# A change to a kernel

A Trainium2 kernel in raw Bass. Each change is traced through the code before it is run; then its result is given, and at the end why.

## The inputs

From the reference program:

~~~python
kernel_name = 'mk_flamingo_gated_d1_seqx_r8_4bc8f0'
~~~

The reference program's inputs, by name, type and shape:

~~~text
x: float32 [32, 64, 512]
ctx_4096: float32 [32, 64, 512]
g_xattn: float32 [1]
g_ffn: float32 [1]
L0_xattn_Wq: float32 [512, 64]
L0_xattn_Wk: float32 [512, 64]
L0_xattn_Wv: float32 [512, 64]
L0_xattn_Wo: float32 [64, 512]
L0_xattn_bo: float32 [64]
L0_xattn_g: float32 [1, 64, 1]
L0_ffn_gate_qweight: int32 [64, 1376]
L0_ffn_gate_scales: float16 [4, 1376]
L0_ffn_gate_zeros: int32 [4, 172]
L0_ffn_up_qweight: int32 [64, 1376]
L0_ffn_up_scales: float16 [4, 1376]
L0_ffn_up_zeros: int32 [4, 172]
L0_ffn_down_qweight: int32 [172, 512]
L0_ffn_down_scales: float16 [11, 512]
L0_ffn_down_zeros: int32 [11, 64]
~~~

## The kernel

This version passes the check below. Parts that the changes do not touch are left out, as marked.

~~~python
from contextlib import ExitStack
import concourse.bass as bass
from concourse import mybir
F32, F32R, BF16, F16, I32 = (mybir.dt.float32, mybir.dt.float32r, mybir.dt.bfloat16, mybir.dt.float16,
                             mybir.dt.int32)
ALU = mybir.AluOpType
ACT = mybir.ActivationFunctionType
AX = mybir.AxisListType
P = 128
BATCH, C, N = 32, 64, 512
HEADS, DH = 8, 64
O = HEADS * DH
OT = O // P
NT = N // P
PAIRS = BATCH // 2
EPS = 1e-5
INTER, GROUP, PACK = 1376, 128, 8
GH = N // GROUP
IT = (INTER + P - 1) // P
ROWS = BATCH * C
CHUNK = 512
CHUNKS = ROWS // CHUNK
TPC = CHUNK // P
# ... lines 24 to 29 stand in the diff
assert IT == DOWNS * (PAIRS // 2 - 2 - GH) + 3
ZW = 16
ZROWS = GH * INTER // PACK // ZW
ZWD = 22
# ... lines 34 to 53 stand in the diff
    count = [0]
    def tt(out, a, b, op):
        ins = pool.tensor_tensor(out, a, b, op)
        count[0] += 1
        if count[0] <= 7:
            ins.then_inc(step, 1)
            pool.wait_ge(step, before + count[0])
# ... lines 61 to 69 left out
def layer(nc, x, ctx, g_xattn, wq, wk, wv, wo, bo, g, matrices, g_ffn, out, xall, stats2, ident, w_gu, d_int,
          ek, ekT, xT_hi, xT_lo, scale_T):
    with ExitStack() as st:
        def sb(name, shape, dt=F32):
            return st.enter_context(nc.sbuf_tensor(name, shape, dt))
        def sem(name):
            return st.enter_context(nc.semaphore(name))
# ... lines 77 to 85 left out
        bo_col, gate_col, g_col, tanh_col, tanh_ffn = (
# ... lines 87 to 101 left out
        d_scale_T = sb("d_scale_T", [P, NJ, IT])
        with ExitStack() as attention_only:
            def at(name, shape, dt=F32):
                return attention_only.enter_context(nc.sbuf_tensor(name, shape, dt))
# ... lines 106 to 135 left out
            nibble = at("nibble", [P, 1], I32)
            zero_words = at("zero_words", [P, ZWD], I32)
            zero_ints = at("zero_ints", [P, ZWD, PACK], I32)
# ... lines 139 to 151 stand in the diff
        small = [st.enter_context(nc.psum_tensor(f"small{i}", [P, 512], F32)) for i in range(2)]
        k_pairs = [k_pair, act_pair]
        drain_ring = [k_pair[:, 0, :], k_pair[:, 1, :], act_pair[:, 0, :], act_pair[:, 1, :]]
        wq_ps, wk_ps, wo_ps = act_pair[:, 0, :], act_pair[:, 1, :], small[0][:, :]
        f_ps = [small[0][:, :], small[1][:, :]]
        z_bank = drain_ring
        gu_bank = [dve_pair[:, 0, :], dve_pair[:, 1, :], small[0][:, :]]
        wq_in, wk_in, wvo_in, small_in = (sem(n) for n in ("wq_in", "wk_in", "wvo_in", "small_in"))
        pool_consts, dve_consts = sem("pool_consts"), sem("dve_consts")
        weights_T, wT_ready, fold_mm, fold_ready = (sem(n) for n in ("weights_T", "wT_ready", "fold_mm", "fold_ready"))
        gate_parts = sem("gate_parts")
        wT_hi_ready, wT_lo_ready = sem("wT_hi_ready"), sem("wT_lo_ready")
        rden_step, norm_step, ss_bounded, bn2_done, yn_ready, rn_mm = (
            sem(n) for n in ("rden_step", "norm_step", "ss_bounded", "bn2_done", "yn_ready", "rn_mm"))
        loaded = [sem("loaded_even"), sem("loaded_odd")]
# ... lines 167 to 169 left out
        t_mm, k_mm, q_mm, kt_mm, b_mm = (sem(n) for n in ("t_mm", "k_mm", "q_mm", "kt_mm", "b_mm"))
        t_max, k_max, k_exp, kt_evac, q_exp, q_norm = (
            sem(n) for n in ("t_max", "k_max", "k_exp", "kt_evac", "q_exp", "q_norm"))
        d_mm, a_mm, m_mm, qmaxT_mm, ct_mm, f_mm, ss_mm = (
            sem(n) for n in ("d_mm", "a_mm", "m_mm", "qmaxT_mm", "ct_mm", "f_mm", "ss_mm"))
        d_evac, a_evac, m_evac, qmaxT_evac, ct_evac, y_evac, ss_evac = (
            sem(n) for n in ("d_evac", "a_evac", "m_evac", "qmaxT_evac", "ct_evac", "y_evac", "ss_evac"))
        kinv_ready, rden_ready, rn_ready, x1_done = (
            sem(n) for n in ("kinv_ready", "rden_ready", "rn_ready", "x1_done"))
        den_spread, rden_gathered, ss_spread, rn_gathered = (
            sem(n) for n in ("den_spread", "rden_gathered", "ss_spread", "rn_gathered"))
        scales_in, s_cast, sT_mm, sT_ready = sem("scales_in"), sem("s_cast"), sem("sT_mm"), sem("sT_ready")
        ln2_step, xn2_ready, xT_mm, xT_hi_ready, xT_lo_ready = (
            sem(n) for n in ("ln2_step", "xn2_ready", "xT_mm", "xT_hi_ready", "xT_lo_ready"))
        zeros_in, packed_in = sem("zeros_in"), sem("packed_in")
# ... lines 185 to 213 stand in the diff
        def half(b):
            return slice(b * C, (b + 1) * C)
        def masks_made(eng):
            eng.wait_ge(pool_consts, POOL_CONSTS)
            eng.wait_ge(dve_consts, DVE_CONSTS)
        def square_denominators(eng, grp):
            eng.dma_start(den_sq[32 * grp:32 * grp + 32, :],
                          den[32 * grp:32 * grp + 4, :].rearrange("h (k m) -> h k m", m=C)).then_inc(den_spread, 16)
        def gather_reciprocals(eng, b, part):
            rows = b * C + part * HEADS
            eng.dma_start(rden_rows[rows:rows + HEADS, :].bitcast(F32).rearrange("r (k m) -> r k m", m=C),
                          rden_parts[half(b), part, :].bitcast(F32)).then_inc(rden_gathered, 16)
        def load_weight_twice(eng, w, dst, done):
            for twice in range(2):
                eng.dma_start(dst[:, :, twice, :], w.rearrange("(t p) c -> p t c", p=P)).then_inc(done, 16)
        @block.sync
        def _(sp):
# ... lines 231 to 257 left out
            def load_weights(p, kind, k, count):
                qweight = matrices[kind][0]
                cols = qweight.shape[1]
                rows = width(k) if kind == 2 and isinstance(k, int) else P
# ... lines 262 to 272 left out
            def step(p, par, project, combine, residual, following=None, more=True):
                if combine:
                    r = p - 1
                    sp.wait_ge(d_evac, r + 1)
                    for grp in range(4 if project else 2):
                        square_denominators(sp, grp)
                    sp.wait_ge(rden_ready, r + 1)
                    for b in range(2 if project else 1):
                        for part in range(2):
                            gather_reciprocals(sp, b, part)
                if residual:
                    r2 = p - 2
                    sp.wait_ge(ss_evac, r2 + 1)
                    for b in range(2):
                        sp.dma_start(ss_sq[half(b), :],
                                     ss_rows[b::32, :].rearrange("q (k m) -> q k m", m=8)).then_inc(ss_spread, 16)
                if residual:
                    sp.wait_ge(rn_ready, 2 * r2 + 2)
                    for part in range(2):
                        sp.dma_start(rn_rows[2 * part:2 * part + 2, :].bitcast(F32).rearrange("b (k m) -> b k m", m=8),
                                     rn_parts[:, part, :].bitcast(F32)).then_inc(rn_gathered, 16)
                if project and more:
                    sp.wait_ge(ct_mm, p + 1)
                    load(p + 2, par)
                if following:
                    load_weights(p + 1, *following)
# ... lines 299 to 306 left out
            step(2 * GH + 1, 1, True, True, True, following=(2, 0, 2))
            with sp.Fori(GH + 1, PAIRS // 2 - 1) as i:
                step(2 * i, 0, True, True, True, following=(2, DOWNS * i - DOWNS * (GH + 1) + 2, 2))
                step(2 * i + 1, 1, True, True, True, following=(2, DOWNS * i - DOWNS * GH, 2))
            step(PAIRS - 2, 0, True, True, True, following=(2, IT - 1, 1), more=False)
            step(PAIRS - 1, 1, True, True, True, more=False)
            sp.wait_ge(w_int, PAIRS - 2)
# ... lines 314 to 319 stand in the diff
            with sp.Fori(0, PAIRS) as tile:
                sp.wait_ge(out_ready, tile + 1)
                sp.dma_start(out_rows[tile], xall[:, tile, :]).then_inc(stored, 16)
            sp.wait_ge(stored, 16 * PAIRS)
        @block.gpsimd
        def _(pool):
            made = [0]
            def then(ins):
                made[0] += 1
                ins.then_inc(pool_consts, 1)
# ... lines 330 to 352 left out
            def step(p, par, residual, following=True):
                if following:
                    ctx_low(p + 1, 1 - par)
                    if not (isinstance(p, int) and p == 0):
                        layernorm(p + 1)
                    x_low(p + 1, 1 - par)
                if residual:
                    inverse_norm(p - 2)
# ... lines 361 to 373 left out
            rows = head_of_row[:, :, :].rearrange("r t (e d) -> r t e d", e=2)
# ... lines 375 to 382 left out
            rows = batch_of_row[:, :].rearrange("r (b c) -> r b c", b=2)
# ... lines 384 to 401 left out
            def second_moments(part):
                first, count = ln2_parts[part]
                before, work = 11 * part, ln2_work[:, first:first + count, :]
                pool.wait_ge(bn2_done, first + count)
                moments(pool, stats2[:, first:first + count, :], work, inv_counts[:, :].unsqueeze(1).to_broadcast([P, count, 2]),
                        half_eps[:, :].unsqueeze(1).to_broadcast([P, count, 2]),
                        minus_half[:, 0:1].unsqueeze(1).to_broadcast([P, count, 1]), ln2_step, before).then_inc(ln2_step, 1)
                pool.wait_ge(ln2_step, before + 8)
                pool.tensor_scalar(work[..., 6:7], work[..., 7:8], XSCALE, None, ALU.mult).then_inc(ln2_step, 1)
                pool.wait_ge(ln2_step, before + 9)
                pool.tensor_tensor(work[..., 4:5], work[..., 0:1], work[..., 6:7], ALU.mult).then_inc(ln2_step, 1)
                pool.wait_ge(ln2_step, before + 10)
                pool.tensor_scalar(work[..., 5:6], work[..., 4:5], -1.0, None, ALU.mult).then_inc(ln2_step, 1)
                pool.wait_ge(ln2_step, before + 11)
            def ffn_normalised(k):
                if k >= 4:
# ... lines 418 to 438 stand in the diff
            step(PAIRS - 1, 1, True, False)
            pool.wait_ge(ct_mm, PAIRS)
            ffn_normalised(2)
            ffn_normalised(3)
            second_moments(1)
            ffn_normalised(4)
            ffn_normalised(5)
# ... lines 446 to 464 stand in the diff
        def _(act):
            load_weight_twice(act, wk, wk_sb, wk_in)
            load_weight_twice(act, wv, wv_sb, wvo_in)
            act.dma_start(wo_sb[:, :], wo).then_inc(wvo_in, 16)
            def ctx_high(p, i, par):
                act.wait_ge(loaded[par], 32 * (i + 1))
                act.activation(cs_hi[:, par, :], ctx_raw[:, par, :], ACT.Copy).then_inc(c_hi, 1)
            def x_high(p, par):
                act.wait_ge(xn_ready, p + 1)
                act.activation(xs_hi[:, par, :], xn[:, :], ACT.Copy).then_inc(x_hi, 1)
            ctx_high(0, 0, 0)
            act.wait_ge(weights_T, 1)
            act.activation(wqT_hi[:, :], wq_ps, ACT.Copy).then_inc(wT_hi_ready, 1)
            act.wait_ge(weights_T, 2)
            act.activation(wkT_hi[:, :], wk_ps, ACT.Copy, scale=-1.0).then_inc(wT_hi_ready, 1)
# ... lines 480 to 500 left out
            def step(p, i, par, project, combine, residual, last=False, drain=False):
                r = p - 1
                first = isinstance(p, int) and p == 0
                def k_exp_tile(t, b):
# ... lines 505 to 508 left out
                    act.activation(ek[:, b, t, :], k_pairs[t % 2][:, b, :], ACT.Exp, bias=kneg[:, b, t:t + 1],
                                   scale=-1.0, accum_out=ksum[:, k_slot(b, t):k_slot(b, t) + 1]).then_inc(k_exp, 1)
# ... lines 511 to 529 left out
                if drain and combine:
# ... lines 531 to 550 left out
                    act.activation(scale_T[:, 0:NJ, :], both[:, :, 0:2 * GH], ACT.Copy, scale=1.0 / XSCALE).then_inc(sT_ready, 1)
                    act.activation(d_scale_T[:, :, :], both[:, :, 2 * GH:], ACT.Copy).then_inc(sT_ready, 1)
                    act.activation(scale_T[:, NJ:IT - 1, :], rest[:, NJ:IT - 1, :], ACT.Copy,
                                   scale=1.0 / XSCALE).then_inc(sT_ready, 1)
                    last_w = width(IT - 1)
                    act.activation(scale_T[0:last_w, IT - 1, :], rest[0:last_w, IT - 1, :], ACT.Copy,
                                   scale=1.0 / XSCALE).then_inc(sT_ready, 1)
                    transposed(3)
# ... lines 559 to 567 stand in the diff
                if not last:
                    ctx_high(p + 1, i + par, 1 - par)
# ... lines 570 to 595 left out
                for t in range(NT):
# ... lines 597 to 600 left out
                    if t == 0:
                        act.wait_ge(ct_mm, p + 1)
                        act.activation(ctxT[:, :, :].rearrange("n t c -> n (t c)"), small[1][:, :],
                                       ACT.Copy).then_inc(ct_evac, 1)
            def transposed(k):
                act.wait_ge(xT_mm, k + 1)
                act.activation(xT_hi[:, :, k * P:(k + 1) * P], xT_bank(k).rearrange("k (g r) -> k g r", g=GH),
                               ACT.Copy).then_inc(xT_hi_ready, 1)
# ... lines 609 to 616 left out
            step(PAIRS - 1, PAIRS // 2 - 1, 1, True, True, True, last=True)
            step(PAIRS, PAIRS // 2, 0, False, True, True, drain=True)
# ... lines 619 to 661 stand in the diff
                act.wait_ge(xT_mm, k - 3)
# ... lines 663 to 696 stand in the diff
            pe.wait_ge(wq_in, 32)
            for t in range(OT):
                last = pe.transpose(wq_ps[:, t * P:(t + 1) * P], wq_sb[:, t, :, :].rearrange("p a c -> p (a c)"), ident[:, :])
# ... lines 700 to 708 left out
            def fold_weights():
                pe.wait_ge(wT_ready, 1)
                for h in range(HEADS):
                    rows = half(h % 2)
# ... lines 713 to 715 left out
            def scales_transposed():
                pe.wait_ge(s_cast, 2)
                for it in range(IT):
                    w = width(it)
                    rows = 2 * GH + (IT if it < NJ else 0)
                    first = it * (2 * GH + IT) if it < NJ else NJ * IT + it * 2 * GH
                    last = pe.transpose(drain_ring[3][0:w, first:first + rows], s_rows[0:rows, it * P:it * P + w],
                                        ident[0:rows, 0:rows])
                last.then_inc(sT_mm, 1)
            def ffn_input(k):
                if k == 3:
# ... lines 727 to 733 stand in the diff
                elif k >= 4:
                    pe.wait_ge(xT_lo_ready, k - 3)
                pe.wait_ge(xn2_ready, k + 1)
                for g in range(GH):
                    last = pe.transpose(xT_bank(k)[:, g * P:(g + 1) * P], xn2[k % 4][:, g * P:(g + 1) * P], ident[:, :])
                last.then_inc(xT_mm, 1)
            def last_output(t):
# ... lines 741 to 747 left out
                if t == OT - 1:
                    last.then_inc(f_mm, 1)
            def last_squared_norms():
                pe.wait_ge(y_evac, 2 * PAIRS)
                for q in range(4):
                    last = pe.matmul(small[1][32 * q:32 * q + 32, 0:P], batch_sum[:, :], ysq[:, q * P:(q + 1) * P],
                                     start=True, stop=True)
                last.then_inc(ss_mm, 1)
# ... lines 756 to 762 stand in the diff
            def step(p, i, par, project, combine, residual, drain=False):
                r = p - 1
# ... lines 765 to 1007 left out
                step(2 * i, i, 0, True, True, True)
                step(2 * i + 1, i, 1, True, True, True)
# ... lines 1010 to 1065 stand in the diff
                    ffn_input(5 + job // 2)
                if it == 0 and job == 4:
# ... lines 1068 to 1090 stand in the diff
        def _(dve):
            def layernorm_stats(p, i, par):
                dve.wait_ge(loaded[par], 32 * (i + 1))
                if not (isinstance(p, int) and p == 0):
                    dve.wait_ge(rstd_ready, p)
                dve.bn_stats(stats[:, :], xall[:, p, :]).then_inc(ln_stats, 1)
            def layernorm_apply(p):
# ... lines 1098 to 1100 left out
                dve.tensor_scalar(xn[:, :], xall[:, p, :], ln_work[:, 0:1], ln_work[:, 7:8], ALU.subtract,
                                  ALU.mult).then_inc(xn_ready, 1)
# ... lines 1103 to 1137 left out
            def less_zero(p, kind, k, count, part):
                rows, cols = weight_rows(kind, k), matrices[kind][0].shape[1]
# ... lines 1140 to 1152 left out
                ins = dve.tensor_tensor(out, packed[0:rows, piece].unsqueeze(1), zero[0:rows, piece].unsqueeze(1), ALU.subtract)
# ... lines 1154 to 1158 left out
            def normed_output(r2):
                dve.wait_ge(rn_mm, r2 + 1)
                dve.wait_ge(y_evac, 2 * (r2 + 1))
                bank = rn_bank(r2) if isinstance(r2, int) else small[0][:, :]
# ... lines 1163 to 1169 left out
            def ffn_low(k):
                cols = slice(k * P, (k + 1) * P)
                if k == 0:
                    dve.wait_ge(a_mm, PAIRS)
                dve.wait_ge(xT_hi_ready, k + 1)
                dve.tensor_tensor(xT_lo[:, :, cols], xT_bank(k).rearrange("k (g r) -> k g r", g=GH),
                                  xT_hi[:, :, cols], ALU.subtract).then_inc(xT_lo_ready, 1)
# ... lines 1177 to 1263 left out
            with dve.Fori(GH + 1, PAIRS // 2 - 1) as i:
                step(2 * i, i, 0, True, True, True, weights=(2, DOWNS * i - DOWNS * (GH + 1), 2))
                step(2 * i + 1, i, 1, True, True, True, weights=(2, DOWNS * i - DOWNS * (GH + 1) + 2, 2))
            step(PAIRS - 2, PAIRS // 2 - 1, 0, True, True, True, weights=(2, IT - 3, 2))
            step(PAIRS - 1, PAIRS // 2 - 1, 1, True, True, True, last=True, weights=(2, IT - 1, 1))
# ... lines 1269 to 1305 stand in the diff
                    ffn_low(4 + job // 2)
                if it == 0 and job == 5:
                    normed_output(PAIRS - 2)
                if it == 0 and job == 7:
                    attended(PAIRS - 2)
                if it == 1 and job == 7:
                    bound_norms(PAIRS - 1)
                if it == 3 and job == 4:
# ... lines 1314 to 1337 stand in the diff
        "L0_xattn_g", "L0_ffn_gate_qweight", "L0_ffn_gate_scales", "L0_ffn_gate_zeros", "L0_ffn_up_qweight",
        "L0_ffn_up_scales", "L0_ffn_up_zeros", "L0_ffn_down_qweight", "L0_ffn_down_scales", "L0_ffn_down_zeros"]
def build(nc, x, ctx, g_xattn, g_ffn, wq, wk, wv, wo, bo, g, gate_q, gate_s, gate_z, up_q, up_s, up_z, down_q, down_s,
          down_z, out):
    with ExitStack() as st:
        xall = st.enter_context(nc.sbuf_tensor("xall", [P, PAIRS, N], F32))
        stats2 = st.enter_context(nc.sbuf_tensor("stats2", [P, PAIRS, 6], F32))
        ident = st.enter_context(nc.sbuf_tensor("ident", [P, P], F32))
        w_gu = st.enter_context(nc.sbuf_tensor("w_gu", [P, 2, GH, INTER], BF16))
        d_int = st.enter_context(nc.sbuf_tensor("d_int", [P, IT, N], F32R))
        ek = st.enter_context(nc.sbuf_tensor("ek", [P, 2, OT, N], F32))
        ekT = st.enter_context(nc.sbuf_tensor("ekT", [P, NT, 2, O], F32))
        xT_hi, xT_lo = (t[:, :, :, :].rearrange("p a b c -> p (a b c)").bitcast(F16).rearrange("p (g r) -> p g r", g=GH)
                        for t in (ek, ekT))
        scale_T = st.enter_context(nc.sbuf_tensor("scale_T", [P, IT, 2 * GH], F32))
# ... lines 1353 to 1368 left out
~~~

## The check

Each version is built for the chip and then run in the instruction-level simulator with its race detector on. The run must end, and the outputs must be finite and agree with the reference within bounds. A version can fail by a data race, a semaphore race, a deadlock, NaN or inf, wrong values, a read of memory that it has not written, or a refusal by the build. The simulator fills memory that was never written with NaN and refuses most reads of bytes that still belong to an earlier tile. The race detector takes semaphore waits and drains, with what follows from them, as order. Queue order serves between TensorE's matmuls and transposes, except in the row-tile case below; on another engine it does not order a compute instruction's write after an earlier compute instruction's read, whatever the distance. It also counts as data races, when nothing orders them, two engines on one PSUM bank and 32-partition quadrant, reads included; two matmuls from different row tiles of one tiling mode into one bank and quadrant; and two Pool instructions in which different Q7 cores both read or both write the same 16 partitions, the cores being counted from each operand's start partition. A wait on an engine's compute instruction covers its earlier compute instructions. Most reads of SBUF or PSUM bytes last written under another tensor's name are refused, padding included.

## Change 1, to the kernel above

~~~diff
--- before.py
+++ after.py
@@ -24,6 +24,8 @@
 UNITS = IT * CHUNKS
 NJ = N // P
 XSCALE = 256.0
+LATE_UNITS = (1, 4, 5, 7, 8, 9, 11, 12)
+PLAIN = slice((NJ - 1) * P, NJ * P)
 HEAD_MASKS, POOL_CONSTS = 13, 25
 DVE_CONSTS = 6
 DOWNS = 4
@@ -34,20 +36,10 @@
 ZROWSD = IT * N // PACK // ZWD
 def width(it):
     return min(P, INTER - it * P)
-def on_vector(n, nt):
-    if n >= UNITS - 2:
-        return True
-    return nt == 0 and n % IT in (1, 2, 7, 8, 9, 10)
-def opened(n):
-    return n % IT == 0
-def sums_before(n, nt):
-    return ((m, s) for m in range(n + 1) for s in range(NJ) if m < n or s <= nt)
-def act_count(n, nt):
-    return sum(not on_vector(*u) for u in sums_before(n, nt))
-def dve_count(n, nt):
-    return sum(on_vector(*u) for u in sums_before(n, nt))
-def add_count(n, nt):
-    return sum(not on_vector(*u) and not opened(u[0]) for u in sums_before(n, nt))
+def adds_done(n, nt):
+    return 2 * (n - n // IT - 1) + nt + 1 if n % IT else 2 * (n - n // IT)
+def groups_done(n, job):
+    return 6 * n + job - (job > GH)
 def at_least(p, n):
     return not isinstance(p, int) or p >= n
 def moments(pool, stats, work, inv_counts, half_eps, minus_half, step, before):
@@ -139,13 +131,17 @@
             zero_plus = at("zero_plus", [P, ZWD * PACK], BF16)
         s_rows16 = zero[0:2 * GH + IT, 0:INTER].bitcast(F16)
         s_rows = packed[0:2 * GH + IT, :].bitcast(F32)
-        acc = sb("acc", [P, 3, 2, CHUNK])
+        acc = sb("acc", [P, 2, 2, CHUNK])
+        d_scale = sb("d_scale", [P, IT, P], F16)
         act_gate = sb("act_gate", [P, CHUNK])
         inter = sb("inter", [P, 2, CHUNK])
-        in_hi, in_lo = sb("in_hi", [P, 3, CHUNK], F32R), sb("in_lo", [P, 3, CHUNK], F32R)
-        y16 = sb("y16", [P, TPC, N], F16)
-        y_scaled = sb("y_scaled", [P, NJ, CHUNK])
-        yT = sb("yT", [P, 2, NJ, CHUNK])
+        in_hi, in_lo = sb("in_hi", [P, 2, CHUNK], F32R), sb("in_lo", [P, 2, CHUNK], F32R)
+        wd_hi, wd_lo = sb("wd_hi", [P, IT, P], F32R), sb("wd_lo", [P, IT, P], F32R)
+        ident16 = sb("ident16", [P, P], F16)
+        y_scaled = sb("y_scaled", [P, 2, CHUNK])
+        yT = sb("yT", [P, NJ - 1, CHUNK])
+        yT16 = sb("yT16", [P, NJ, CHUNK], F16)
+        wd = sb("wd", [P, IT, P])
         zeros_plus = [nc.dram_tensor(f"zeros_plus{m}", shape, BF16, kind="Internal").ap()
                       for m, shape in enumerate(((GH, INTER), (GH, INTER), (IT, N)))]
         dve_pair, k_pair, act_pair = (st.enter_context(nc.psum_tensor(f"pair{i}", [P, 2, 512], F32)) for i in range(3))
@@ -185,29 +181,34 @@
         nib, w_int = sem("nib"), sem("w_int")
         zwords_in, zints_ready, zplus_ready, zplus_out = (
             sem(n) for n in ("zwords_in", "zints_ready", "zplus_ready", "zplus_out"))
-        tanh_ready = sem("tanh_ready")
+        d_scale_in, tanh_ready = sem("d_scale_in"), sem("tanh_ready")
+        d_scaled, d_hi, d_lo, ident16_made = (sem(n) for n in ("d_scaled", "d_hi", "d_lo", "ident16_made"))
         gu_mm, s0_done, acc_done, gs_ready, inter_ready, in_hi_ready, in_lo_ready = (
             sem(n) for n in ("gu_mm", "s0_done", "acc_done", "gs_ready", "inter_ready", "in_hi_ready", "in_lo_ready"))
-        z_mm, z_act, z_dve, z_add, yT_mm = (sem(n) for n in ("z_mm", "z_act", "z_dve", "z_add", "yT_mm"))
-        y16_ready, out_ready, stored = sem("y16_ready"), sem("out_ready"), sem("stored")
+        z_mm, z_act, z_dve, z_add, y_plain, yT_mm = (
+            sem(n) for n in ("z_mm", "z_act", "z_dve", "z_add", "y_plain", "yT_mm"))
+        out_ready, stored = sem("out_ready"), sem("stored")
         ln2_parts = [(0, PAIRS - 4), (PAIRS - 4, 2), (PAIRS - 2, 1), (PAIRS - 1, 1)]
         def unpacked_in(p, kind):
             if kind < 2:
                 return 16 * (p - 1)
             return 16 * (2 * GH + 2 * (p - 1 - 2 * GH) - (1 if isinstance(p, int) and p == PAIRS - 1 else 0))
+        def late_input(n):
+            return LATE_UNITS.index(n) + 2 * TPC if n in LATE_UNITS else None
         def rn_bank(r2):
             return z_bank[0] if r2 == PAIRS - 2 else small[1 if r2 == PAIRS - 1 else 0][:, :]
         def xT_bank(k):
             return drain_ring[k % 4] if k < 2 * TPC else small[1][:, :]
-        def yT_bank(j, t):
-            return (gu_bank + [small[1][:, :]])[t] if j == CHUNKS - 1 else small[1][:, :]
+        def y_rows(j, t):
+            bank = dve_pair[:, 0, :] if j == CHUNKS - 1 and t >= 2 else small[1][:, :]
+            return bank.bitcast(F16)[:, (t % 2) * N:(t % 2 + 1) * N]
         def summed(eng, n, nt):
-            if on_vector(n, nt):
-                eng.wait_ge(z_dve, dve_count(n, nt))
-            elif opened(n):
-                eng.wait_ge(z_act, act_count(n, nt))
+            if nt == 2:
+                eng.wait_ge(z_dve, n + 1)
+            elif n % IT:
+                eng.wait_ge(z_add, adds_done(n, nt))
             else:
-                eng.wait_ge(z_add, add_count(n, nt))
+                eng.wait_ge(z_act, 2 * n + nt + 1)
         block = st.enter_context(nc.Block())
         x_rows = x.rearrange("(p two) c n -> p (two c) n", two=2)
         ctx_rows = ctx.rearrange("(p two) c n -> p (two c) n", two=2)
@@ -314,6 +315,7 @@
             for m in range(2):
                 sp.dma_start(s_rows16[m * GH:(m + 1) * GH, :], matrices[m][1]).then_inc(scales_in, 16)
             sp.dma_start(s_rows16[2 * GH:2 * GH + IT, 0:N], matrices[2][1]).then_inc(scales_in, 16)
+            sp.dma_start(d_scale[:, :, :], matrices[2][1][:, PLAIN].partition_broadcast(P)).then_inc(d_scale_in, 16)
             step(PAIRS, 0, False, True, True)
             step(PAIRS + 1, 1, False, False, True)
             out_rows = out.rearrange("(p two) c n -> p (two c) n", two=2)
@@ -418,21 +420,41 @@
                     pool.wait_ge(xT_mm, k - 3)
                 pool.tensor_scalar(xn2[k % 4], xall[:, k, :], ln2_work[:, k, 0:1], ln2_work[:, k, 6:7],
                                    ALU.subtract, ALU.mult).then_inc(xn2_ready, 1)
+            def plain_scaled():
+                pool.wait_ge(f_mm, PAIRS)
+                pool.wait_ge(w_int, PAIRS - 2)
+                pool.wait_ge(d_scale_in, 16)
+                for its in (slice(0, IT - 1), slice(IT - 1, IT)):
+                    rows = P if its.start == 0 else width(IT - 1)
+                    pool.tensor_tensor(wd[0:rows, its, :], d_int[0:rows, its, PLAIN].bitcast(F32),
+                                       d_scale[0:rows, its, :], ALU.mult).then_inc(d_scaled, 1)
+            def activated(n):
+                w = width(n % IT)
+                pool.wait_ge(gs_ready, n + 1)
+                pool.wait_ge(acc_done, 6 * n + 6)
+                if n >= 2:
+                    pool.wait_ge(in_hi_ready, n - 1)
+                    pool.wait_ge(in_lo_ready, n - 1)
+                pool.tensor_tensor(inter[0:w, n % 2, :], act_gate[0:w, :], acc[0:w, n % 2, 1, :],
+                                   ALU.mult).then_inc(inter_ready, 1)
             def low_part(n):
-                it = n % IT
-                w = width(it)
+                w = width(n % IT)
                 pool.wait_ge(in_hi_ready, n + 1)
-                if n >= 3:
-                    pool.wait_ge(z_mm, NJ * (n - 2))
-                pool.tensor_tensor(in_lo[0:w, n % 3, :], inter[0:w, n % 2, :], in_hi[0:w, n % 3, :].bitcast(F32),
+                if n >= 2:
+                    pool.wait_ge(z_mm, NJ * (n - 1))
+                pool.tensor_tensor(in_lo[0:w, n % 2, :], inter[0:w, n % 2, :], in_hi[0:w, n % 2, :].bitcast(F32),
                                    ALU.subtract).then_inc(in_lo_ready, 1)
             def add_sum(n, nt):
-                if n < 0 or on_vector(n, nt) or opened(n):
+                it = n % IT
+                if n < 0 or it == 0 or n == UNITS - 1:
                     return
-                total = yT[:, n // IT % 2, nt, :]
-                pool.wait_ge(z_act, act_count(n, nt))
+                total = yT[:, nt, :]
+                pool.wait_ge(z_act, 2 * n + nt + 1)
                 summed(pool, n - 1, nt)
-                pool.tensor_tensor(total, total, y_scaled[:, nt, :], ALU.add).then_inc(z_add, 1)
+                if it == IT - 1 and n >= IT:
+                    pool.wait_ge(yT_mm, TPC * (n // IT))
+                pool.tensor_tensor(yT16[:, nt, :] if it == IT - 1 else total, total, y_scaled[:, nt, :],
+                                   ALU.add).then_inc(z_add, 1)
             second_moments(0)
             ffn_normalised(0)
             ffn_normalised(1)
@@ -446,19 +468,23 @@
             ffn_normalised(6)
             step(PAIRS, 0, True, False)
             ffn_normalised(7)
+            plain_scaled()
             for n in range(UNITS):
-                add_sum(n - 3, 3)
+                if n:
+                    activated(n - 1)
+                add_sum(n - 3, 1)
                 if n:
                     low_part(n - 1)
                 if n == 1:
                     step(PAIRS + 1, 1, True, False)
+                if n == 2:
                     second_moments(2)
-                for nt in range(3):
-                    add_sum(n - 2, nt)
-                if n == 4:
+                if n == 5:
                     second_moments(3)
-            add_sum(UNITS - 3, 3)
-            low_part(UNITS - 1)
+                add_sum(n - 2, 0)
+            add_sum(UNITS - 3, 1)
+            add_sum(UNITS - 2, 0)
+            add_sum(UNITS - 2, 1)
         def k_slot(b, t):
             return b * OT + t
         @block.scalar
@@ -559,9 +585,6 @@
                     transposed(4)
                     return
                 if drain:
-                    transposed(5)
-                    transposed(6)
-                    transposed(7)
                     act.wait_ge(yn_ready, r - 1)
                     outputs()
                     return
@@ -619,43 +642,44 @@
             def open_sum(n, m):
                 it = n % IT
                 w = width(it)
-                act.wait_ge(gu_mm, 8 * n + m + 1)
-                if n >= 3:
-                    act.wait_ge(inter_ready, n - 2)
-                act.activation(acc[0:w, n % 3, m, :], gu_bank[m][0:w, :], ACT.Copy,
+                act.wait_ge(gu_mm, 8 * n + GH * m + 1)
+                if n >= 2 and m == 0:
+                    act.wait_ge(gs_ready, n - 1)
+                elif n >= 2:
+                    act.wait_ge(inter_ready, n - 1)
+                act.activation(acc[0:w, n % 2, m, :], gu_bank[(8 * n + GH * m) % 3][0:w, :], ACT.Copy,
                                scale=scale_T[0:w, it, 4 * m:4 * m + 1]).then_inc(s0_done, 1)
             def silu(n):
                 w = width(n % IT)
-                act.wait_ge(acc_done, 6 * n + 5)
+                act.wait_ge(acc_done, 6 * n + 3)
                 if n:
                     act.wait_ge(inter_ready, n)
-                act.activation(act_gate[0:w, :], acc[0:w, n % 3, 0, :], ACT.Silu).then_inc(gs_ready, 1)
+                act.activation(act_gate[0:w, :], acc[0:w, n % 2, 0, :], ACT.Silu).then_inc(gs_ready, 1)
             def high_part(n):
                 w = width(n % IT)
                 act.wait_ge(inter_ready, n + 1)
-                if n >= 3:
-                    act.wait_ge(z_mm, NJ * (n - 2))
-                act.activation(in_hi[0:w, n % 3, :], inter[0:w, n % 2, :], ACT.Copy).then_inc(in_hi_ready, 1)
+                if n >= 2:
+                    act.wait_ge(z_mm, NJ * (n - 2) + 1)
+                act.activation(in_hi[0:w, n % 2, :], inter[0:w, n % 2, :], ACT.Copy).then_inc(in_hi_ready, 1)
+            def plain_high():
+                for part, its in enumerate((slice(0, IT - 1), slice(IT - 1, IT))):
+                    rows = P if its.start == 0 else width(IT - 1)
+                    act.wait_ge(d_scaled, part + 1)
+                    act.activation(wd_hi[0:rows, its, :], wd[0:rows, its, :], ACT.Copy).then_inc(d_hi, 1)
             def scaled(n, nt):
-                if n < 0 or on_vector(n, nt):
+                if n < 0:
                     return
                 j, it = divmod(n, IT)
                 act.wait_ge(z_mm, NJ * n + nt + 1)
-                if opened(n):
-                    if j >= 2:
-                        act.wait_ge(yT_mm, TPC * (j - 1))
-                    target = yT[:, j % 2, nt, :]
-                else:
-                    used = [m for m in range(n) if not on_vector(m, nt) and not opened(m)]
-                    if used:
-                        act.wait_ge(z_add, add_count(used[-1], nt))
-                    target = y_scaled[:, nt, :]
-                act.activation(target, z_bank[nt], ACT.Copy, scale=d_scale_T[:, nt, it:it + 1]).then_inc(z_act, 1)
-            def half_precision(j, t):
-                act.wait_ge(yT_mm, TPC * j + t + 1)
+                if n:
+                    act.wait_ge(z_add, adds_done(n - 1, nt))
+                act.activation(y_scaled[:, nt, :] if it else yT[:, nt, :], z_bank[nt], ACT.Copy,
+                               scale=d_scale_T[:, nt, it:it + 1]).then_inc(z_act, 1)
+            def plain_sum(j):
+                act.wait_ge(z_mm, NJ * IT * (j + 1))
                 if j:
-                    act.wait_ge(out_ready, TPC * (j - 1) + t + 1)
-                act.activation(y16[:, t, :], yT_bank(j, t), ACT.Copy).then_inc(y16_ready, 1)
+                    act.wait_ge(yT_mm, TPC * j)
+                act.activation(yT16[:, NJ - 1, :], z_bank[NJ - 1], ACT.Copy).then_inc(y_plain, 1)
             def ffn_normalised(k):
                 part = [n for n, (start, _) in enumerate(ln2_parts) if k >= start][-1]
                 act.wait_ge(ln2_step, 11 * (part + 1))
@@ -663,34 +687,37 @@
                 act.activation(xn2[k % 4], xall[:, k, :], ACT.Identity, bias=ln2_work[:, k, 5:6],
                                scale=ln2_work[:, k, 6:7]).then_inc(xn2_ready, 1)
             for n in range(UNITS):
-                j, it = divmod(n, IT)
-                if n:
-                    silu(n - 1)
                 open_sum(n, 0)
-                open_sum(n, 1)
-                if n == 0:
-                    step(PAIRS + 1, PAIRS // 2, 1, False, False, True, drain=True)
-                    ffn_normalised(8)
-                    ffn_normalised(9)
+                if late_input(n - 1):
+                    transposed(late_input(n - 1))
                 if n == 1:
                     act.wait_ge(ss_mm, PAIRS)
                     act.activation(ss_rows[:, :], small[1][:, 0:P], ACT.Copy).then_inc(ss_evac, 1)
-                scaled(n - 2, 0)
                 if n:
                     high_part(n - 1)
+                else:
+                    transposed(5)
+                    transposed(6)
+                open_sum(n, 1)
+                scaled(n - 2, 0)
+                if n == 0:
+                    transposed(7)
+                silu(n)
+                if n == 0:
+                    act.activation(ident16[:, :], ident[:, :], ACT.Copy).then_inc(ident16_made, 1)
+                    step(PAIRS + 1, PAIRS // 2, 1, False, False, True, drain=True)
+                    plain_high()
+                    ffn_normalised(8)
+                    ffn_normalised(9)
                 scaled(n - 2, 1)
-                if 1 <= n <= 2 * TPC:
-                    transposed(2 * TPC - 1 + n)
-                if 1 <= n <= 2 * TPC - 2:
-                    ffn_normalised(2 * TPC + 1 + n)
-                if j and 3 <= it < 3 + TPC:
-                    half_precision(j - 1, it - 3)
-                scaled(n - 2, 2)
-                scaled(n - 2, 3)
-            silu(UNITS - 1)
+                if n > IT and n % IT == 1:
+                    plain_sum(n // IT - 1)
+                if late_input(n) and late_input(n) < PAIRS - 2:
+                    ffn_normalised(late_input(n) + 2)
             high_part(UNITS - 1)
-            for t in range(TPC):
-                half_precision(CHUNKS - 1, t)
+            scaled(UNITS - 2, 0)
+            scaled(UNITS - 2, 1)
+            plain_sum(CHUNKS - 1)
         @block.tensor
         def _(pe):
             pe.wait_ge(pool_consts, 2)
@@ -727,7 +754,7 @@
                     pe.wait_ge(sT_ready, 4)
                 elif k == 2 * TPC:
                     pe.wait_ge(ss_evac, PAIRS)
-                elif k == 2 * TPC + 2:
+                elif k == 2 * TPC + 1:
                     pe.wait_ge(yn_ready, PAIRS)
                 elif k > 2 * TPC:
                     pe.wait_ge(xT_lo_ready, k)
@@ -756,7 +783,7 @@
             def late_inverse_norm(r2):
                 pe.wait_ge(rn_gathered, 32 * (r2 + 1))
                 if r2 == PAIRS - 1:
-                    pe.wait_ge(xT_lo_ready, 2 * TPC + 2)
+                    pe.wait_ge(xT_lo_ready, 2 * TPC + 1)
                 else:
                     pe.wait_ge(xT_lo_ready, TPC + 1)
                 pe.matmul(rn_bank(r2), spread_batch[0:C, :], rn_rows[0:C, :], start=True, stop=True).then_inc(rn_mm, 1)
@@ -1010,56 +1037,72 @@
             step(PAIRS, PAIRS // 2, 0, False, True, True, drain=True)
             def gate_up(n, job):
                 j, it = divmod(n, IT)
-                w, (g, m) = width(it), divmod(job, 2)
+                w, (m, g) = width(it), divmod(job, GH)
                 if n == 0 and job == 0:
                     pe.wait_ge(w_int, PAIRS - 2)
-                    pe.wait_ge(xT_lo_ready, TPC)
-                if it == 0 and job == 0 and j:
-                    pe.wait_ge(xT_lo_ready, PAIRS)
-                if job >= 5:
-                    pe.wait_ge(acc_done, 6 * n + job - 4)
-                elif job >= 3:
-                    pe.wait_ge(s0_done, 2 * n + job - 2)
-                elif n:
-                    pe.wait_ge(acc_done, 6 * n + (-1, 0, -2)[job])
+                if it == 0 and job == 0:
+                    pe.wait_ge(xT_lo_ready, TPC * (j + 1))
+                count = 8 * n + job
+                if count >= 3:
+                    n_was, job_was = divmod(count - 3, 8)
+                    if job_was % GH == 0:
+                        pe.wait_ge(s0_done, 2 * n_was + job_was // GH + 1)
+                    else:
+                        pe.wait_ge(acc_done, groups_done(n_was, job_was))
                 lhsT = w_gu[:, m, g, it * P:it * P + w]
                 rows = slice(j * CHUNK, (j + 1) * CHUNK)
-                pe.matmul(gu_bank[job % 3][0:w, :], lhsT, xT_hi[:, g, rows], start=True, stop=False)
-                pe.matmul(gu_bank[job % 3][0:w, :], lhsT, xT_lo[:, g, rows], start=False, stop=True).then_inc(gu_mm, 1)
-            def down_product(n, k):
+                pe.matmul(gu_bank[count % 3][0:w, :], lhsT, xT_hi[:, g, rows], start=True, stop=False)
+                pe.matmul(gu_bank[count % 3][0:w, :], lhsT, xT_lo[:, g, rows], start=False, stop=True).then_inc(gu_mm, 1)
+            def high_product(n, nt):
+                j, it = divmod(n, IT)
+                w = width(it)
+                if nt == 0:
+                    pe.wait_ge(in_hi_ready, n + 1)
+                if n == 0 and nt == 0:
+                    pe.wait_ge(xT_lo_ready, 2 * TPC)
+                    pe.wait_ge(yn_ready, PAIRS - 1)
+                elif n and nt == 2:
+                    pe.wait_ge(z_dve, n)
+                elif n and nt < 2:
+                    pe.wait_ge(z_act, 2 * (n - 1) + nt + 1)
+                elif it == 0 and j:
+                    pe.wait_ge(y_plain, j)
+                if nt == NJ - 1:
+                    if n == 0:
+                        pe.wait_ge(d_lo, 2)
+                    pe.matmul(z_bank[nt], wd_hi[0:w, it, :], in_hi[0:w, n % 2, :], start=it == 0, stop=False)
+                    pe.matmul(z_bank[nt], wd_lo[0:w, it, :], in_hi[0:w, n % 2, :], start=False, stop=False)
+                else:
+                    pe.matmul(z_bank[nt], d_int[0:w, it, nt * P:(nt + 1) * P], in_hi[0:w, n % 2, :], start=True, stop=False)
+            def low_product(n, nt):
                 it = n % IT
-                w, (nt, low) = width(it), divmod(k, 2)
-                if low:
-                    if nt == 0:
-                        pe.wait_ge(in_lo_ready, n + 1)
+                w = width(it)
+                if nt == 0:
+                    pe.wait_ge(in_lo_ready, n + 1)
+                if nt == NJ - 1:
+                    pe.matmul(z_bank[nt], wd_hi[0:w, it, :], in_lo[0:w, n % 2, :], start=False,
+                              stop=it == IT - 1).then_inc(z_mm, 1)
                 else:
-                    if nt == 0:
-                        pe.wait_ge(in_hi_ready, n + 1)
-                    if n == 0:
-                        if nt == 0:
-                            pe.wait_ge(xT_lo_ready, 2 * TPC)
-                            pe.wait_ge(yn_ready, PAIRS - 1)
-                    elif on_vector(n - 1, nt):
-                        pe.wait_ge(z_dve, dve_count(n - 1, nt))
-                    else:
-                        pe.wait_ge(z_act, act_count(n - 1, nt))
-                ins = pe.matmul(z_bank[nt], d_int[0:w, it, nt * P:(nt + 1) * P], (in_hi, in_lo)[low][0:w, n % 3, :],
-                                start=not low, stop=bool(low))
-                if low:
-                    ins.then_inc(z_mm, 1)
+                    pe.matmul(z_bank[nt], d_int[0:w, it, nt * P:(nt + 1) * P], in_lo[0:w, n % 2, :], start=False,
+                              stop=True).then_inc(z_mm, 1)
             def rows_transposed(j, t):
-                for nt in range(NJ):
-                    if t == 0:
+                if t >= 2 and j < CHUNKS - 1:
+                    pe.wait_ge(out_ready, TPC * j + t - 1)
+                elif t == 0 and j:
+                    pe.wait_ge(out_ready, TPC * j)
+                elif t == 0:
+                    pe.wait_ge(ident16_made, 1)
+                    pe.wait_ge(xT_lo_ready, PAIRS)
+                if j == CHUNKS - 1 and t == 2:
+                    pe.wait_ge(acc_done, 6 * UNITS)
+                for nt in (0, 3, 2, 1):
+                    if t == 0 and nt == NJ - 1:
+                        pe.wait_ge(y_plain, j + 1)
+                    elif t == 0 and j == CHUNKS - 1:
+                        pe.wait_ge(z_dve, UNITS + (0, 2, 1)[nt])
+                    elif t == 0:
                         summed(pe, IT * j + IT - 1, nt)
-                if j == CHUNKS - 1:
-                    if t == 0:
-                        pe.wait_ge(acc_done, 6 * UNITS)
-                        pe.wait_ge(y16_ready, TPC * j)
-                elif t or j:
-                    pe.wait_ge(y16_ready, TPC * j + t)
-                for nt in range(NJ):
-                    last = pe.transpose(yT_bank(j, t)[:, nt * P:(nt + 1) * P], yT[:, j % 2, nt, t * P:(t + 1) * P],
-                                        ident[:, :])
+                    last = pe.transpose(y_rows(j, t)[:, nt * P:(nt + 1) * P], yT16[:, nt, t * P:(t + 1) * P], ident16[:, :])
                 last.then_inc(yT_mm, 1)
             def rest_of_attention(it, job):
                 if it == 0 and job in (1, 3, 5):
@@ -1068,23 +1111,30 @@
                     late_inverse_norm(PAIRS - 2)
                 if it == 1 and job == 2:
                     last_squared_norms()
-                if 1 <= it <= 2 * TPC and job == 5:
-                    ffn_input(2 * TPC - 1 + it)
+                if late_input(it) and job == 7:
+                    ffn_input(late_input(it))
                 if it == 3 and job == 1:
                     late_inverse_norm(PAIRS - 1)
             for n in range(UNITS):
                 j, it = divmod(n, IT)
                 for job in range(8):
                     gate_up(n, job)
-                    if n >= 2:
-                        down_product(n - 2, job)
-                    if j == 0:
-                        rest_of_attention(it, job)
-                    elif job == 1 and 3 <= it < 3 + TPC:
+                    if n >= 2 and job < NJ:
+                        high_product(n - 2, job)
+                    elif n >= 2:
+                        low_product(n - 2, job - NJ)
+                    if n <= LATE_UNITS[-1]:
+                        rest_of_attention(n, job)
+                    if j and job == 1 and 3 <= it < 3 + TPC:
                         rows_transposed(j - 1, it - 3)
-            for n in (UNITS - 2, UNITS - 1):
-                for k in range(8):
-                    down_product(n, k)
+            for nt in range(NJ):
+                high_product(UNITS - 2, nt)
+            for nt in range(NJ):
+                low_product(UNITS - 2, nt)
+            for nt in range(NJ):
+                high_product(UNITS - 1, nt)
+            for nt in range(NJ):
+                low_product(UNITS - 1, nt)
             for t in range(TPC):
                 rows_transposed(CHUNKS - 1, t)
         @block.vector
@@ -1269,37 +1319,55 @@
             step(PAIRS, PAIRS // 2, 0, False, True, True, drain=True)
             def add_group(n, job):
                 it = n % IT
-                w, (g, m) = width(it), divmod(job, 2)
+                w, (m, g) = width(it), divmod(job, GH)
                 dve.wait_ge(gu_mm, 8 * n + job + 1)
                 if g == 1:
                     dve.wait_ge(s0_done, 2 * n + m + 1)
                 else:
-                    dve.wait_ge(acc_done, 6 * n + job - 3)
-                dve.scalar_tensor_tensor(out=acc[0:w, n % 3, m, :], in0=gu_bank[job % 3][0:w, :],
-                                         scalar=scale_T[0:w, it, 4 * m + g:4 * m + g + 1], in1=acc[0:w, n % 3, m, :],
+                    dve.wait_ge(acc_done, groups_done(n, job) - 1)
+                dve.scalar_tensor_tensor(out=acc[0:w, n % 2, m, :], in0=gu_bank[(8 * n + job) % 3][0:w, :],
+                                         scalar=scale_T[0:w, it, 4 * m + g:4 * m + g + 1], in1=acc[0:w, n % 2, m, :],
                                          op0=ALU.mult, op1=ALU.add).then_inc(acc_done, 1)
-            def activated(n):
-                w = width(n % IT)
-                dve.wait_ge(gs_ready, n + 1)
-                dve.wait_ge(acc_done, 6 * n + 6)
-                if n >= 2:
-                    dve.wait_ge(in_lo_ready, n - 1)
-                dve.tensor_tensor(inter[0:w, n % 2, :], act_gate[0:w, :], acc[0:w, n % 3, 1, :],
+            def last_activated():
+                w = width(IT - 1)
+                dve.wait_ge(gs_ready, UNITS)
+                dve.wait_ge(acc_done, 6 * UNITS)
+                dve.wait_ge(in_lo_ready, UNITS - 2)
+                dve.tensor_tensor(inter[0:w, (UNITS - 1) % 2, :], act_gate[0:w, :], acc[0:w, (UNITS - 1) % 2, 1, :],
                                   ALU.mult).then_inc(inter_ready, 1)
+            def last_low_part():
+                n, w = UNITS - 1, width(IT - 1)
+                dve.wait_ge(in_hi_ready, n + 1)
+                dve.wait_ge(z_mm, NJ * (n - 1))
+                dve.tensor_tensor(in_lo[0:w, n % 2, :], inter[0:w, n % 2, :], in_hi[0:w, n % 2, :].bitcast(F32),
+                                  ALU.subtract).then_inc(in_lo_ready, 1)
+            def plain_low():
+                for part, its in enumerate((slice(0, IT - 1), slice(IT - 1, IT))):
+                    rows = P if its.start == 0 else width(IT - 1)
+                    dve.wait_ge(d_hi, part + 1)
+                    dve.tensor_tensor(wd_lo[0:rows, its, :], wd[0:rows, its, :],
+                                      wd_hi[0:rows, its, :].bitcast(F32), ALU.subtract).then_inc(d_lo, 1)
             def add_sum(n, nt):
-                if n < 0 or not on_vector(n, nt):
+                if n < 0:
                     return
                 j, it = divmod(n, IT)
-                total = yT[:, j % 2, nt, :]
+                total, scale = yT[:, nt, :], d_scale_T[:, nt, it:it + 1]
                 dve.wait_ge(z_mm, NJ * n + nt + 1)
+                if it == 0:
+                    if n:
+                        dve.wait_ge(z_dve, n)
+                    dve.tensor_scalar(total, z_bank[nt], scale, None, ALU.mult).then_inc(z_dve, 1)
+                    return
                 summed(dve, n - 1, nt)
-                dve.scalar_tensor_tensor(out=total, in0=z_bank[nt], scalar=d_scale_T[:, nt, it:it + 1], in1=total,
-                                         op0=ALU.mult, op1=ALU.add).then_inc(z_dve, 1)
+                if it == IT - 1 and j:
+                    dve.wait_ge(yT_mm, TPC * j)
+                dve.scalar_tensor_tensor(out=yT16[:, nt, :] if it == IT - 1 else total, in0=z_bank[nt], scalar=scale,
+                                         in1=total, op0=ALU.mult, op1=ALU.add).then_inc(z_dve, 1)
             def fed_forward(j, t):
                 tile = TPC * j + t
                 dve.wait_ge(tanh_ready, 1)
-                dve.wait_ge(y16_ready, tile + 1)
-                dve.scalar_tensor_tensor(out=xall[:, tile, :], in0=y16[:, t, :], scalar=tanh_ffn[:, 0:1],
+                dve.wait_ge(yT_mm, tile + 1)
+                dve.scalar_tensor_tensor(out=xall[:, tile, :], in0=y_rows(j, t), scalar=tanh_ffn[:, 0:1],
                                          in1=xall[:, tile, :], op0=ALU.mult, op1=ALU.add).then_inc(out_ready, 1)
             def rest_of_attention(it, job):
                 if it == 0 and job in (3, 5, 7):
@@ -1314,24 +1382,26 @@
                     normed_output(PAIRS - 1)
                 if it == 3 and job == 7:
                     attended(PAIRS - 1)
-                if 1 <= it <= 2 * TPC and job == 7:
-                    ffn_low(2 * TPC - 1 + it)
+                if late_input(it - 1) and job == 3:
+                    ffn_low(late_input(it - 1))
+                if it == 1 and job == 4:
+                    plain_low()
             for n in range(UNITS):
                 j, it = divmod(n, IT)
-                if n:
-                    activated(n - 1)
-                for job in range(2, 8):
-                    add_group(n, job)
-                    if job == 3:
-                        add_sum(n - 2, 0)
-                    if j == 0:
-                        rest_of_attention(it, job)
+                add_sum(n - 3, 2)
+                for job in range(8):
+                    if job % GH:
+                        add_group(n, job)
+                    if n <= LATE_UNITS[-1] + 1:
+                        rest_of_attention(n, job)
                 if j and 3 <= it < 3 + TPC:
                     fed_forward(j - 1, it - 3)
-            activated(UNITS - 1)
-            for n in (UNITS - 2, UNITS - 1):
-                for nt in range(NJ):
-                    add_sum(n, nt)
+            last_activated()
+            add_sum(UNITS - 3, 2)
+            add_sum(UNITS - 2, 2)
+            last_low_part()
+            for nt in (0, 2, 1):
+                add_sum(UNITS - 1, nt)
             for t in range(TPC):
                 fed_forward(CHUNKS - 1, t)
 _INS = ["x", "ctx_4096", "g_xattn", "g_ffn", "L0_xattn_Wq", "L0_xattn_Wk", "L0_xattn_Wv", "L0_xattn_Wo", "L0_xattn_bo",
~~~

### Trace

1. Hunks in order, with IT=11, CHUNKS=4, UNITS=44, NJ=4, GH=4, TPC=4, PAIRS=16.
- Constants: `LATE_UNITS`, `PLAIN` = columns 384:512.
- Counters: `adds_done` and `groups_done` replace the old ones.
- SBUF: `acc`, `in_hi`, `in_lo` go to 2 slots. New are `d_scale`, `wd_hi`, `wd_lo`, `ident16`, `yT16`, `wd`. `yT` and `y_scaled` shrink, and `y16` goes.
- Semaphores: new `d_scale_in`, `d_scaled`, `d_hi`, `d_lo`, `ident16_made`, `y_plain`. `y_rows` is an F16 view of `small[1]` or `dve_pair[:,0]`.
- SP: broadcast DMA into `d_scale`.
- Pool: `plain_scaled`, `activated`, new `add_sum`, new loop order.
- ACT: the drain loses `transposed(5..7)`. New are `plain_high`, `plain_sum` and the loop order.
- PE: waits at k=9, bank `count % 3`, `high_product`, `low_product`, F16 `rows_transposed`.
- DVE: `last_activated`, `last_low_part`, `plain_low`, and `fed_forward` reading PSUM.

2. Space per partition, in bytes. Old: acc 12288, in_hi and in_lo 12288, y16 4096, y_scaled 8192, yT 16384, total 53248. New: acc 8192, d_scale 2816, in_hi and in_lo 8192, wd_hi and wd_lo 11264, ident16 256, y_scaled 4096, yT 6144, yT16 4096, wd 5632, total 50688. The total shrinks.

3. First writes. These tensors are allocated after `attention_only` closes, so they may overlay its bytes. In that region `acc` takes 0..8192 and `d_scale` takes 8192..11008. Does the `d_scale` DMA land on live attention data? SP issues it after `step(PAIRS - 1, ...)`, whose last printed waits are `rn_ready` 2*13+2 and `d_evac` 15, then `w_int` 14. Attention is still finishing pairs 14 and 15 at that point. The `at` allocations (lines 106 to 135) are left out, so which tensors own those bytes cannot be read. `wd` is written after `f_mm` 16 and `w_int` 14, and is read only in the rows written: [0:128, 0:10] and [0:96, 10]. `wd_hi` follows `d_scaled`, and `wd_lo` follows `d_hi`. `high_product(0,3)` waits `d_lo` 2.

4. Gate and up banks. `gate_up(1,0)` has count 8, bank 2. Its previous user is count 5, (0,5), and `groups_done(0,5)` = 5-1 = 4. DVE counts jobs 1,2,3,5 as 1..4, which matches. For (1,3), count 11, the previous user is (1,0), and it waits `s0_done` 3, the value of `open_sum(1,0)`. `add_group(n,2)` waits 6n+1, its own predecessor.

5. `acc` with two slots. `open_sum(n,0)` waits `gs_ready` n-1, which is `silu(n-2)`, itself behind `acc_done`. `open_sum(n,1)` waits `inter_ready` n-1, which is `activated(n-2)`. `silu(n)` waits `inter_ready` n before rewriting `act_gate`. Both slots are guarded.

6. `in_hi`. `high_part(n)` waits `z_mm` 4(n-2)+1, which is `low_product(n-2,0)`. All four high products of n-2 precede it on PE, and the Trainium skill, "PSUM — Partial Sum Buffer", states that matmuls complete in program order. Pool's `low_part(n-2)` also reads that slot. `activated(n)` waits `in_lo_ready` n-1 before raising `inter_ready` n+1, which closes it for n up to 42.

7. The last unit. `last_activated` reads `dve.wait_ge(in_lo_ready, UNITS - 2)` = 42. `low_part(m)` raises the count to m+1, so 42 is `low_part(41)`. That is the last reader of slot 43%2 = 1, so the count equals n-1 for n=43. `low_part(41)` waited `in_hi_ready` 42, covering ACT's read too. Can `last_low_part` increment `in_lo_ready` unordered against Pool's 43rd increment? It waits `z_mm` 168, and the preceding `add_sum(42,2)` waits `z_mm` 171. That is `low_product(42,2)`, behind PE's wait `in_lo_ready` 43, so the order holds. For `inter_ready`, `silu(43)` waits 43 before `gs_ready` 44, so DVE's 44th increment follows Pool's.

8. Sum counts. `adds_done(1,0)` = 1, `(10,1)` = 20, `(11,·)` = 20, `(12,0)` = 21. Pool issues (n-3,1) then (n-2,0), giving (1,0), (1,1), (2,0) in that order. `scaled(11,0)` waits `adds_done(10,0)` = 19, the add that last read `yT[:,0]`. `scaled(12,0)` waits 20. The tail covers (41,1), (42,0), (42,1), ending at `adds_done(42,1)` = 2*38+2 = 78. DVE's `add_sum(43,0)` waits 77 and `z_mm` 173. `z_dve` reaches 43 after (42,2), then 44, 45, 46 for nt 0, 2, 1. PE waits 44+(0,2,1)[nt], giving nt0=44, nt2=45, nt1=46, all matching.

9. `z_bank[3]` accumulates over it=0..10 with `start=it == 0`. Do other writers touch `drain_ring[3]`? `xT_bank(7)` is released by the `xT_lo_ready` 8 wait in `high_product(0,0)`. `plain_sum(0)` waits `z_mm` 44, and `high_product(11,3)` waits `y_plain` 1. No other `first_mm` falls in that bank.

10. Sharing `small[1]`. Uses in PE order: squared norms (n=1), k=8 (n=1), the last inverse norm (n=3, after `xT_lo_ready` 9), k=9 (n=4, after `yn_ready` 16), k=10..15 (each after `xT_lo_ready` k). `rows_transposed(0,0)` at n=14 waits `xT_lo_ready` 16. The two halves of `y_rows` lie in one bank. `rows_transposed(0,1)` writes columns 512:1024 of `small[1]`. For t=1 no branch applies: `t >= 2` is false and both `t == 0` branches are false. `fed_forward(0,0)` reads columns 0:512 of the same bank after only `yT_mm` 1.

11. Is there an indirect order? DVE issues `fed_forward(0,0)` at the end of n=14, after `add_group(14,7)`, which raises `acc_done` to 90. PE runs `rows_transposed(0,1)` after `gate_up(15,1)`. That has count 121, previous user 118 = (14,6), wait 84+5 = 89. `gate_up(15,0)` waits 88. `high_product(13,0)` and `(13,1)` wait `in_hi_ready` 14 and `z_act` 25 and 26. ACT produced these in its iteration 14, behind `acc_done` 87 at most. None follows `out_ready` 1. The Trainium skill, "PSUM — Partial Sum Buffer", says a different address in the same bank and quadrant still collides. The PE write and the DVE read cover all 128 partitions of one bank with no order between them, which the check counts as a race.

12. Remaining places. At t=2 the wait is `out_ready` 1, while `fed_forward(0,1)` reads the other half, the same fault. In the tail, t=1 again meets `fed_forward(3,0)` unguarded. F16 transposes with unit step and even runs write aligned words. Chunk 1 needs `xT_lo_ready` 8, chunk 2 needs 12 (k=11 at n=7), chunk 3 needs 16. `ffn_low(5..7)` wait on `transposed(5..7)`, which ACT issues at n=0 with `open_sum(0,1)` in between. PE reaches job 4 without needing k=7, so no cycle shows.

13. Weighing. The counts close and the space shrinks. The early `d_scale` DMA is a possible overlay fault whose deciding lines are left out. The missing order on `small[1]` between `rows_transposed(0,1)` and `fed_forward(0,0)` stands in the printed lines on every schedule. The forecast is a data race, a PSUM bank conflict first met at unit 15.

Verdict before the run: it fails with a data race (chance of passing: 10 in 100).

### Result

The version failed with a data race.

~~~text
PsumBankConflict: PSUM bank conflict (core 0): PE WRITE(small1) and the earlier DVE READ(small1) both use PSUM bank 7, partitions 0-31, and nothing orders them: the earlier instruction is DVE instruction #549 and engine PE is only synchronized with DVE instructions through #547.
Prior Instruction I-7485 : DVE TensorScalarPtr wait:S[yT_mm]>=1 out=[dt.float32@xall_set:[[8192, 128], [1, 512]]] in=[dt.float16@small1_set:[[1024, 128], [1, 512]], dt.float32@tanh_ffn_set:[[1, 128], [1, 1]], dt.float32@xall_set:[[8192, 128], [1, 512]]] op0=AluOpType.mult reverse0=False op1=AluOpType.add reverse1=False apply_transpose=False is_tensor_scalar_addr=False is_scalar_tensor_tensor=True is_tensor_tensor_scan=False negate_second_output=False  update:S[out_ready]++1
Current Instruction I-5023 :  PE Matmult out=[dt.float16@small1_set+512:[[1024, 128], [1, 128]]] in=[dt.float16@ident16_set:[[128, 128], [1, 128]], dt.float16@yT16_set+128:[[2048, 128], [1, 128]]] start_tensor_calc=True stop_tensor_calc=True is_transpose=True tile_size=(128, 128) tile_position=(0, 0) 
~~~

## Trying a fix

Step 11 found this: the PE write at `small1_set+512` is `rows_transposed(0, 1)`, and the DVE read after `yT_mm` 1 is `fed_forward(0, 0)`, both in bank 7. Step 12's t=2 and last-chunk cases need the same cure: wait for the preceding tile's `out_ready`.

~~~diff
--- before.py
+++ after.py
@@ -1087,8 +1087,6 @@
                               stop=True).then_inc(z_mm, 1)
             def rows_transposed(j, t):
-                if t >= 2 and j < CHUNKS - 1:
-                    pe.wait_ge(out_ready, TPC * j + t - 1)
-                elif t == 0 and j:
-                    pe.wait_ge(out_ready, TPC * j)
+                if (j or t) and not (j == CHUNKS - 1 and t == 2):
+                    pe.wait_ge(out_ready, TPC * j + t)
                 elif t == 0:
                     pe.wait_ge(ident16_made, 1)
~~~

Each write to a `y_rows` bank now follows the DVE read of the tile before it. The exception, t=2 of the last chunk, moves to `dve_pair` behind `acc_done` 264. At unit 15, `out_ready` 1 needs only DVE's unit 14, whose PE products are already issued, so no cycle appears. Space and counts stay unchanged. A fault in the tail, or one resting on left-out lines, remains the main risk. Chance of passing: 82 in 100.

The patched version passed the check.

The run confirms the order on the simulator only, as the patched version was not run on a chip. The patch cures the fault, t=3 of every chunk included, which step 12 does not name. It gives up PE filling one half of a `y_rows` bank while DVE reads the other. Tile 3 of the last chunk could use `dve_pair[:, 1, :]` instead, free after `acc_done` 264; that was not tried.

## Why change 1 failed

The Trainium skill, "PSUM — Partial Sum Buffer", gives the rule: two engines on one bank and quadrant collide even at different addresses, so column halves separate nothing. Before the change, in chunks 0 to 2, `pe.wait_ge(y16_ready, TPC * j + t)` held each write behind ACT's copy of the previous tile, and the four tiles of the last chunk had a bank each. A chip would be harmed too when the two overlap (not run): `PSUM_COLLISION`, status 1004, and the reader mostly gets wrong data.

The trace in hindsight. Steps 10 and 11 decided it, and both hold when recounted.

The further conflicts of step 12 were not reached by the first run. Step 12 misses t=3: in chunks 0 to 2 the change waits there for `out_ready` 4j+2, which does not cover `fed_forward(j, 2)`. The patched version orders t=1, 2 and 3 of chunks 0 to 2 behind `out_ready` 4j+1, 4j+2 and 4j+3, and t=1 and t=3 of the last chunk behind 13 and 15.

Step 3's doubt about `d_scale` rested on left-out allocations. Its `d_evac` 15 is not among the last printed waits of that `step`: `rden_ready` 15 and `ss_evac` 14 stand between it and `rn_ready` 28. The patched version keeps that DMA unchanged and passes, so the doubt is settled for the simulator only. Step 9's "No other `first_mm`" rested partly on left-out PE lines.

To carry over. When a change double-buffers by splitting one PSUM bank into column halves, check that any two accesses by different engines to that bank and the same 32-partition quadrant are ordered, whichever halves they touch and reads included. Run the wait's branches for each tile index, since one index may take none.
